# A change to a kernel

A Trainium2 kernel in raw Bass. Each change is traced through the code before it is run; then its result is given, and at the end why.

## The inputs

From the reference program:

~~~python
kernel_name = 'mk_audio_tower_d1_tok_audfeat2048_r4_40c506'
~~~

The reference program's inputs, by name, type and shape:

~~~text
x: float32 [64, 4096, 1]
L0_tok_W: float32 [512, 128]
L0_tok_b: float32 [512]
L0_attn_Wq: float32 [3, 512, 512]
L0_attn_Wk: float32 [3, 512, 512]
L0_attn_Wv: float32 [3, 512, 512]
L0_attn_fc_w: float32 [512, 512]
L0_attn_fc_b: float32 [512]
L0_ffn_gate_w: float32 [512, 8]
L0_ffn_w1: float32 [8, 512, 448]
L0_ffn_w2: float32 [8, 448, 512]
L0_ffn_w3: float32 [8, 512, 448]
L0_ffn_sw1: float32 [512, 448]
L0_ffn_sw2: float32 [448, 512]
L0_ffn_sw3: float32 [512, 448]
L0_ffn_expert_bias: float32 [8]
~~~

## The kernel

This version passes the check below. Parts that the changes do not touch are left out, as marked.

~~~python
import concourse.bass as bass
from concourse import mybir
from contextlib import ExitStack
BATCH, SAMPLES = 64, 4096
PATCH, STRIDE = 128, 64
SEQ = (SAMPLES - PATCH) // STRIDE + 1
PAD_SEQ = 64
DIM, HEADS, HID, EXPERTS, TOPK = 512, 3, 448, 8, 2
P, LOG_P = 128, 7
TOKENS = BATCH * PAD_SEQ
# ... lines 11 to 23 stand in the diff
        def sb(name, shape, dt=f32):
            return ctx.enter_context(nc.sbuf_tensor(name, shape, dt))
# ... lines 26 to 110 stand in the diff
        z, prob, choice, iota_e, eq, oh1, oh2, M, incl, pos = (te() for _ in range(10))
        tmp = te()
# ... lines 113 to 117 left out
        totals, ntiles, ends, starts = (words(EXPERTS) for _ in range(4))
# ... lines 119 to 130 left out
        te_sum = words(SLOT_TILES, parts=1)
        bank = [ctx.enter_context(nc.psum_tensor(f"bank{i}", [P, DIM], f32)) for i in range(8)]
# ... lines 133 to 138 stand in the diff
        s_issue = sem("s_issue")
        s_const = sem("s_const")
        s_pc = sem("s_pc")
        s_dv = sem("s_dv")
# ... lines 143 to 167 stand in the diff
        def _(sp):
            sp.dma_start(A_T[:, :, 0:PATCH], tokW.rearrange("(k p) q -> p k q", p=P)).then_inc(s_tok, 16)
            with nc.allow_non_contiguous_dma(reason="512 words of bias, one in a channel's partition"):
                sp.dma_start(A_T[:, :, PATCH:A1], tokb.rearrange("(k p a) -> p k a", p=P, a=1)).then_inc(s_tok, 16)
            for m, w in enumerate((WqT, WkT, WvT)):
                for h in range(HEADS):
# ... lines 174 to 196 stand in the diff
            def link(ins):
                n[0] += 1
                ins.then_inc(s_pc, 1)
                pool.wait_ge(s_pc, n[0])
# ... lines 201 to 207 left out
            link(nc.gpsimd.memset(neg_half[:], -0.5))
# ... lines 209 to 222 stand in the diff
                pool.dma_start(patches[:, 0:PATCH], patch_rows(i * P, P)).then_inc(s_patch, 16)
            pool.dma_start(patches[:, 0:PATCH], patch_rows(0, P)).then_inc(s_patch, 16)
            def stores(i):
                pool.wait_ge(T["t_acc"], i + 1)
                pool.dma_start(out_t[bass.ds(i, 1)].rearrange("a p d -> (a p) d"), acc[:]).then_inc(s_accst, 16)
            def store_xn(i):
                pool.wait_ge(T["t_xn"], i + 1)
                pool.dma_start(xn_t[bass.ds(i, 1)].rearrange("a p d -> (a p) d"), xn[:]).then_inc(s_xnst, 16)
            def powers(i):
                pool.wait_ge(T["t_vare"], i + 1)
                nc.gpsimd.tensor_tensor(rstd[:], varsum[:], neg_half[:], ALU.pow).then_inc(T["t_rstd"], 1)
# ... lines 234 to 288 left out
                nc.gpsimd.tensor_copy(score[c][:], slot_score[:, bass.ds(j, 1)]).then_inc(R["e_idx"], 1)
# ... lines 290 to 297 left out
                nc.gpsimd.tensor_copy(s_idx[:], slot_idx[:, bass.ds(j, 1)]).then_inc(R["e_sidx"], 1)
# ... lines 299 to 319 left out
        def _(act_e):
            A = nc.scalar.activation
            for n in range(3 * HEADS * KT):
                act_e.wait_ge(s_wa, n + 1)
                A(qkvA[:, n // KT, n % KT, :], bank[n % 8][:, 0:A1], ACT.Copy).then_inc(s_wae, 1)
            for h in range(HEADS):
                act_e.wait_ge(s_gf, h + 1)
                b = 4 * (h % 2)
                A(GT[:, h, :], bank[b][:, 0:P], ACT.Copy)
# ... lines 329 to 351 stand in the diff
                    act_e.wait_ge(T["t_nmx"], a + 1)
                    for h in range(HEADS):
                        ins = A(ex[:, h, :], s2[:, h, :], ACT.Exp, bias=nmx[:, h:h + 1], scale=rscale[:, 0:1],
# ... lines 355 to 365 stand in the diff
                    act_e.wait_ge(T["t_xn"], a + 1)
                    if ffn:
                        act_e.wait_ge(T["t_acc"], a)
                    A(h2[:], bank[4][:], ACT.Copy).then_inc(T["t_h2sb"], 1)
            act_e.wait_ge(s_const, 1)
# ... lines 371 to 377 left out
            act_e.wait_ge(r_ez, 1)
            A(prob[:], z[:], ACT.Exp).then_inc(r_exp, 1)
# ... lines 380 to 386 stand in the diff
                act_e.wait_ge(R["e_idx"], j + 1)
                act_e.wait_ge(R["e_act"], j)
# ... lines 389 to 395 stand in the diff
            h_out(0)
# ... lines 397 to 407 left out
        def _(dve):
            V = nc.vector
            n = [0]
            def link(ins):
                n[0] += 1
                ins.then_inc(s_dv, 1)
                dve.wait_ge(s_dv, n[0])
# ... lines 415 to 418 left out
            V.tensor_tensor(bc2[:].unsqueeze(2), A_T[:, :, PATCH:A1], A_T[:, :, PATCH:A1], ALU.mult).then_inc(s_cen, 1)
            dve.wait_ge(s_sps, 1)
            V.tensor_scalar(S[:], bank[1][:, 0:A1], 1.0 / DIM, None, ALU.mult)
# ... lines 422 to 436 stand in the diff
                    V.tensor_scalar(varsum[:], varsum[:], s00e[:, 0:1], None, ALU.add).then_inc(T["t_vare"], 1)
                    dve.wait_ge(T["t_rstd"], a + 1)
# ... lines 439 to 444 stand in the diff
                    dve.wait_ge(T["t_csb"], a + 1)
                    dve.wait_ge(T["t_scps"], a + 1)
                    step("t_s1", a, V.tensor_tensor(
                        s1[:], bank[2][:, 0:HEADS * PAD_SEQ].rearrange("p (h n) -> p h n", h=HEADS)[:, :, 0:SEQ],
                        c_sb[:].unsqueeze(2).broadcast_to([P, HEADS, SEQ]), ALU.add))
                    dve.wait_ge(T["t_rbc"], a + 1)
                    step("t_s2", a, V.tensor_tensor(
                        s2[:], s1[:], Rbc[:, 0:SEQ].unsqueeze(1).broadcast_to([P, HEADS, SEQ]), ALU.mult))
                    step("t_mx", a, V.reduce_max(mx[:], s2[:], axis=AX.X))
                    dve.wait_ge(T["t_rm"], a + 1)
                    V.tensor_scalar(nmx[:], mx[:], rscale[:, 0:1], -1.0, ALU.mult, ALU.mult).then_inc(T["t_nmx"], 1)
                if ffn:
# ... lines 457 to 462 stand in the diff
                    step("t_winv", a, V.tensor_scalar(winv[:], winv[:], rmask[:, 0:1], None, ALU.mult))
# ... lines 464 to 468 left out
                if ffn:
                    dve.wait_ge(T["t_sact"], f + 1)
# ... lines 471 to 479 stand in the diff
                    dve.wait_ge(s_const, 1)
                    dve.wait_ge(T["t_stats"], a + 1)
                    step("t_aggr", a, V.bn_aggr(aggr[:], stats[:]))
                    V.tensor_scalar(var2[:], aggr[:, 1:2], EPS, None, ALU.add).then_inc(T["t_var2"], 1)
# ... lines 484 to 492 left out
                    V.tensor_tensor(acc[:], bank[5][:], h2[:], ALU.add).then_inc(T["t_acc"], 1)
# ... lines 494 to 533 left out
            link(V.tensor_scalar(totals[:], incl[:, TILES - 1, :], float(P - 1), None, ALU.add))
# ... lines 535 to 540 stand in the diff
            link(V.tensor_tensor(incl[:], incl[:], rank_ps, ALU.add))
# ... lines 542 to 553 left out
            link(V.tensor_tensor(te_cmp[:], iota_s[0:1, :].unsqueeze(2).broadcast_to([1, SLOT_TILES, EXPERTS]),
# ... lines 555 to 560 stand in the diff
                cols = bass.ds((2 * g + b) * CG, CG)
# ... lines 562 to 580 left out
            V.tensor_copy(slot_score[:], bank[2][:, SLOT_TILES:2 * SLOT_TILES]).then_inc(r_done, 1)
            def gate(t, c):
                j = 2 * t + c
                dve.wait_ge(R["e_gate"], j + 1)
                dve.wait_ge(R["e_h3ps"], j + 1)
                dve.wait_ge(R["e_htps"], j)
# ... lines 587 to 604 stand in the diff
            MM = nc.tensor.matmul
            pe.wait_ge(s_tok, 32)
            pe.wait_ge(s_const, 1)
# ... lines 608 to 617 left out
            for n in range(3 * HEADS * KT):
# ... lines 619 to 626 left out
                ins.then_inc(s_wa, 1)
            pe.wait_ge(s_wae, 3 * HEADS * KT)
            pe.wait_ge(s_fc, 16)
# ... lines 630 to 636 stand in the diff
                                      (bank[b + 1][0:1, 0:1], QA[:, :, P:A1], KA[:, :, P:A1]),
# ... lines 638 to 640 left out
                ins.then_inc(s_gf, 1)
# ... lines 642 to 651 stand in the diff
                nc.tensor.transpose(bank[0][:, 0:P], patches[:, 0:P], ident[:]).then_inc(T["t_pt"], 1)
# ... lines 653 to 662 stand in the diff
                        ins = nc.tensor.transpose(bank[7][:, k * P:(k + 1) * P], xn[:, k * P:(k + 1) * P], ident[:])
                    ins.then_inc(T["t_xtps"], 1)
                if attend:
                    for h in range(HEADS):
                        ins = MM(bank[1][:, h * P:(h + 1) * P], GT[:, h, :], PT[:], start=True, stop=True)
                    ins.then_inc(T["t_ups"], 1)
# ... lines 669 to 677 stand in the diff
                        q = slice(half * PAD_SEQ, (half + 1) * PAD_SEQ)
# ... lines 679 to 686 stand in the diff
                            ins = MM(bank[2][q, h * PAD_SEQ:(h + 1) * PAD_SEQ], U[:, h, q], PT[:, q],
# ... lines 688 to 701 stand in the diff
                       start=True, stop=True)
                    for h in range(HEADS):
                        ins = MM(bank[1][0:HEADS, HEADS * P:(HEADS + 1) * P], onehot_h[:, h, :], mixw[:, h, :],
# ... lines 705 to 728 stand in the diff
            with pe.Fori(1, TILES - 2) as i:
# ... lines 730 to 751 left out
            nc.tensor.transpose(bank[3][:, 0:P], ident[:], ident[:]).then_inc(r_list, 1)
            pe.wait_ge(r_done, 1)
# ... lines 754 to 797 stand in the diff
            with pe.Fori(1, SLOT_TILES // 2) as t:
                slot_tile(t, 0)
# ... lines 800 to 806 stand in the diff
    import concourse.bacc as bacc
# ... lines 808 to 820 stand in the diff
    args = [nc.dram_tensor(f"in_{n}", a.shape, mybir.dt.from_np(a.dtype), kind="ExternalInput").ap()
# ... lines 822 to 827 left out
~~~

## The check

Each version is built for the chip and then run in the instruction-level simulator with its race detector on. The run must end, and the outputs must be finite and agree with the reference within bounds. A version can fail by a data race, a semaphore race, a deadlock, NaN or inf, wrong values, a read of memory that it has not written, or a refusal by the build. The simulator fills memory that was never written with NaN and refuses most reads of bytes that still belong to an earlier tile.

## Change 1, to the kernel above

~~~diff
--- before.py
+++ after.py
@@ -11,13 +11,17 @@
 TILES = TOKENS // P
 KT = DIM // P
 HB = HID // KT
-SLOT_TILES = (TOKENS * TOPK + EXPERTS * (P - 1)) // P
+SLOT_TILES = (TOKENS * TOPK + TOPK * (P - 1) + (EXPERTS - TOPK) * P) // P
 assert SLOT_TILES % 2 == 1
 EPS = 1e-5
 A1 = PATCH + 1
-W_WORDS = 2 * KT * HID + KT * DIM
-def audio_tower(nc, x, tokWT, tokW, tokb, WqT, WkT, WvT, fcT, fcb, gate_w, w1, w2, w3, sw1, sw2, sw3, ebias, out):
-    f32, u32 = mybir.dt.float32, mybir.dt.uint32
+BLK = 2 * HID + DIM
+CHUNKS = EXPERTS * KT
+assert CHUNKS == TILES
+W_WORDS = KT * BLK
+GW = HID + EXPERTS
+def audio_tower(nc, x, tokWT, tokW, tokb, WqT, WkT, WvT, fcT, fcb, wpack, swpack, ebias, out):
+    f32, f32r, u32 = mybir.dt.float32, mybir.dt.float32r, mybir.dt.uint32
     ALU, ACT, AX = mybir.AluOpType, mybir.ActivationFunctionType, mybir.AxisListType
     ctx = ExitStack()
     with ctx:
@@ -26,85 +30,104 @@
         def sem(name):
             return ctx.enter_context(nc.semaphore(name))
         xn_dram = nc.dram_tensor("xn_rows", [TOKENS + P, DIM], f32, kind="Internal").ap()
-        experts = sb("experts", [P, EXPERTS * W_WORDS])
-        place = [0]
-        def words(n, *dims, parts=P):
-            a = place[0]
-            place[0] += n
-            assert place[0] <= EXPERTS * W_WORDS
-            v = experts[0:parts, a:a + n]
-            if len(dims) == 2:
-                v = v.rearrange("p (a b) -> p a b", a=dims[0])
-            if len(dims) == 3:
-                v = v.rearrange("p (a b c) -> p a b c", a=dims[0], b=dims[1])
-            return v
+        parts_dram = nc.dram_tensor("expert_parts", [CHUNKS, P, 2 * BLK], f32, kind="Internal").ap()
+        def words_of(tensor):
+            place = [0]
+            def words(n, *dims, parts=P):
+                a = place[0]
+                place[0] += n
+                assert place[0] <= tensor.shape[1], (place[0], tensor.shape)
+                v = tensor[0:parts, a:a + n]
+                if len(dims) == 2:
+                    v = v.rearrange("p (a b) -> p a b", a=dims[0])
+                if len(dims) == 3:
+                    v = v.rearrange("p (a b c) -> p a b c", a=dims[0], b=dims[1])
+                return v
+            return words
+        def both(name, shape, dt, name2, shape2, dt2, skip=0):
+            start = (nc.sbuf_base + 31) // 32 * 32
+            return sb(name, shape, dt), nc.alloc_sbuf_tensor_at(name2, shape2, dt2, offset=start + 4 * skip)
+        ring, fold = both("ring", [P, 2 * 2 * W_WORDS], f32r, "fold", [P, 2 * 2 * W_WORDS], f32)
+        words = words_of(fold)
         qkvT = words(3 * HEADS * KT * DIM, 3 * HEADS, KT, DIM)
         fcT_sb = words(KT * DIM, KT, DIM)
+        sw_raw = fold[:, 0:KT * GW + KT * HID + KT * DIM]
+        assert sw_raw.shape[1] <= HEADS * KT * DIM
+        FOLDED = 3 * HEADS * KT * A1 + KT * A1 + A1 + KT
+        cutting, blk_hl = both("cutting", [P, FOLDED], f32, "blk_hl", [P, 2, BLK], f32r, skip=BLK)
+        assert FOLDED >= 3 * BLK
+        words = words_of(cutting)
         qkvA = words(3 * HEADS * KT * A1, 3 * HEADS, KT, A1)
         A_T = words(KT * A1, KT, A1)
-        EARLY = 5
-        assert place[0] <= EARLY * W_WORDS - 2 * A1
         A_mean = words(A1)
         bc2 = words(KT)
-        place[0] = EARLY * W_WORDS
-        sw_sb = words(W_WORDS)
-        sw1_sb = sw_sb[:, 0:KT * HID].rearrange("p (k h) -> p k h", k=KT)
-        sw3_sb = sw_sb[:, KT * HID:2 * KT * HID].rearrange("p (k h) -> p k h", k=KT)
-        sw2_sb = sw_sb[0:HB, 2 * KT * HID:].rearrange("p (k d) -> p k d", k=KT)
-        F = words(HEADS * DIM, HEADS, DIM)
-        tokWT_sb = words(DIM)
-        tail = words(DIM, parts=HEADS + 2)
+        blk_raw = cutting[:, 0:BLK]
+        SW_WORDS = KT * GW + KT * HID + KT * DIM
+        shared, scratch = both("shared", [P, 2 * SW_WORDS], f32r, "scratch", [P, 2 * SW_WORDS], f32)
+        def shared_part(half):
+            o = half * SW_WORDS
+            return (shared[:, o:o + KT * GW].rearrange("p (k h) -> p k h", k=KT),
+                    shared[:, o + KT * GW:o + KT * (GW + HID)].rearrange("p (k h) -> p k h", k=KT),
+                    shared[0:HB, o + KT * (GW + HID):o + SW_WORDS].rearrange("p (k d) -> p k d", k=KT))
+        sw1g_hl, sw3_hl, sw2_hl = zip(shared_part(0), shared_part(1))
+        F_hl = sb("F_hl", [P, 2, HEADS, DIM], f32r)
+        tokWT_hl = sb("tokWT_hl", [P, 2, DIM], f32r)
+        TAIL = HEADS + 2
+        tail = sb("tail", [64 + TAIL, DIM], f32r)
+        y0 = sb("y0", [64 + TAIL, P], f32r)
+        small = sb("small", [P, 3 * P + A1 + 3 * HEADS + 1 + 2 * A1 + P + 4 + 2 * P + 64 + 5 * HEADS + 10 + 9 + 1 + 64 + P + 8])
+        words = words_of(small)
         GT = words(HEADS * P, HEADS, P)
         g_row = words(HEADS)
         g_col = words(HEADS)
         g00 = words(HEADS, parts=1)
+        g00_bc = words(HEADS)
         S = words(A1)
         s00e = words(1)
-        gw_sb = words(KT * EXPERTS, KT, EXPERTS)
         patches = words(A1)
         dots = words(A1)
         PT = words(P)
-        U = words(HEADS * P, HEADS, P)
         varsum, rstd, rscale, rmask = words(1), words(1), words(1), words(1)
         diag = words(P)
         c_sb = words(HEADS)
         Rbc = words(PAD_SEQ)
-        s1 = words(HEADS * SEQ, HEADS, SEQ)
-        s2 = words(HEADS * SEQ, HEADS, SEQ)
         mx, nmx, esum, winv = words(HEADS), words(HEADS), words(HEADS), words(HEADS)
-        ex = words(HEADS * SEQ, HEADS, SEQ)
-        mixw = words(HEADS * P, HEADS, P)
-        YT = words(HEADS * P, HEADS, P)
-        y0 = words(P, parts=HEADS + 2)
-        h2 = words(DIM)
         stats, aggr, var2, rstd2 = words(6), words(2), words(1), words(1)
         neg_half = words(1)
-        xn = words(DIM)
-        xnT = words(DIM, KT, P)
-        gate_t = words(HID)
-        act = words(HID)
-        hT = words(KT * P, KT, P)
-        acc = words(DIM)
         onehot_h = words(HEADS * HEADS, HEADS, HEADS)
         mask = words(1)
         ones1 = words(PAD_SEQ)
         ones_row = words(P, parts=1)
+        PT_hl = sb("PT_hl", [P, 2, P], f32r)
+        U = sb("U", [P, HEADS, P])
+        s1 = sb("s1", [P, HEADS, SEQ])
+        s2 = s1
+        ex = sb("ex", [P, HEADS, SEQ])
+        mixw = sb("mixw", [P, HEADS, P])
+        YT_hl = sb("YT_hl", [P, 2, HEADS, P], f32r)
+        h2 = sb("h2", [P, DIM])
+        xn = sb("xn", [P, DIM])
+        xnT_hl = sb("xnT_hl", [P, 2, KT, P], f32r)
+        gate_t = sb("gate_t", [P, HID])
+        act = sb("act", [P, HID])
+        hT_hl = sb("hT_hl", [P, 2, KT, P], f32r)
+        acc = sb("acc", [P, DIM])
+        tail_raw = acc[0:TAIL, :]
+        tokWT_raw = xn
         ident = sb("ident", [P, P])
         ones = sb("ones", [P, P])
         logits = sb("logits", [P, TILES, EXPERTS])
         slot_idx = sb("slot_idx", [P, SLOT_TILES], u32)
         slot_score = sb("slot_score", [P, SLOT_TILES])
         tile_expert = sb("tile_expert", [1, SLOT_TILES], u32)
+        tile_half = sb("tile_half", [1, SLOT_TILES], u32)
+        first_tile = sb("first_tile", [1, EXPERTS], u32)
         g_idx = [sb(f"g_idx{c}", [P, 1], u32) for c in range(2)]
         s_idx = sb("s_idx", [P, 1], u32)
         score = [sb(f"score{c}", [P, 1]) for c in range(2)]
-        xg = [sb(f"xg{c}", [P, DIM]) for c in range(2)]
-        xgT = sb("xgT", [P, KT, P])
-        rgate = sb("rgate", [P, HID])
-        ract = sb("ract", [P, HID])
-        rhT = sb("rhT", [P, KT, P])
-        y_sb = sb("y_sb", [P, DIM])
-        place[0] = EARLY * W_WORDS
+        xg = [xn, h2]
+        xgT_hl, rgate, ract, rhT_hl, y_sb = xnT_hl, gate_t, act, hT_hl, acc
+        words = words_of(scratch)
         TE = TILES * EXPERTS
         def te():
             return words(TE, TILES, EXPERTS)
@@ -133,6 +156,10 @@
         s_tok, s_fc = sem("s_tok"), sem("s_fc")
         s_qkv = [sem(f"s_qkv{m}") for m in range(3 * HEADS)]
         s_bload, s_patch, s_plast = sem("s_bload"), sem("s_patch"), sem("s_plast")
+        s_sw = sem("s_sw")
+        s_raw, s_cut = sem("s_raw"), sem("s_cut")
+        c_hi, c_lo = sem("c_hi"), sem("c_lo")
+        w_hi, w_lo, w_F = sem("w_hi"), sem("w_lo"), sem("w_F")
         s_expert = sem("s_expert")
         s_zrow, s_xnst, s_accst = sem("s_zrow"), sem("s_xnst"), sem("s_accst")
         s_gather, s_scatter = [sem(f"s_gather{c}") for c in range(2)], sem("s_scatter")
@@ -143,25 +170,19 @@
         s_mean, s_cen, s_sps = sem("s_mean"), sem("s_cen"), sem("s_sps")
         s_bc2, s_ssb, s_wa, s_wae, s_gf, s_gfe = (sem(n) for n in ("s_bc2", "s_ssb", "s_wa", "s_wae", "s_gf", "s_gfe"))
         s_f128, s_folded = sem("s_f128"), sem("s_folded")
-        names = ("t_vare t_var2 t_tanh t_pt t_ptsb t_sps t_cps t_ups t_var t_rstd t_diag t_usb t_csb t_rps t_rbc t_scps t_s1 t_s2 t_mx t_nmx "
+        names = ("t_vare t_var2 t_tanh t_ptlo t_ylo t_xlo t_hlo t_pt t_ptsb t_sps t_cps t_ups t_var t_rstd t_diag t_usb t_csb t_rps t_rbc t_scps t_s1 t_s2 t_mx t_nmx "
                  "t_exp t_rm t_esi t_winv t_mixw t_yps t_ysb t_h2ps t_stats t_aggr t_rstd2 t_xn t_h2sb t_xtps t_xtsb "
-                 "t_gps t_lg t_h1ps t_h3ps t_sact t_act t_htps t_htsb t_ops t_acc").split()
+                 "t_lg t_h1ps t_h3ps t_sact t_act t_htps t_htsb t_ops t_acc").split()
         T = {n: sem(n) for n in names}
         r_exp, r_ez, r_M, r_rank, r_oh, r_ohused, r_list, r_done = (
             sem(n) for n in ("r_exp", "r_ez", "r_M", "r_rank", "r_oh", "r_ohused", "r_list", "r_done"))
-        names = "e_idx e_sidx e_xps e_xsb e_h1ps e_h3ps e_gate e_act e_htps e_htsb e_yps e_ysb".split()
+        names = "e_idx e_sidx e_xps e_xsb e_h1ps e_h3ps e_gate e_act e_htps e_htsb e_yps e_ysb e_xlo e_hlo".split()
         R = {n: sem(n) for n in names}
         block = ctx.enter_context(nc.Block())
-        w1_d = w1.rearrange("e (k p) h -> e p k h", p=P)
-        w3_d = w3.rearrange("e (k p) h -> e p k h", p=P)
-        w2_d = w2.rearrange("e (k p) d -> e p k d", p=HB)
         out_t = out[0:TOKENS, :].rearrange("(t p) d -> t p d", p=P)
         xn_t = xn_dram[0:TOKENS, :].rearrange("(t p) d -> t p d", p=P)
-        def expert_view(e):
-            o = e * W_WORDS
-            return (experts[:, o:o + KT * HID].rearrange("p (k h) -> p k h", k=KT),
-                    experts[:, o + KT * HID:o + 2 * KT * HID].rearrange("p (k h) -> p k h", k=KT),
-                    experts[0:HB, o + 2 * KT * HID:o + W_WORDS].rearrange("p (k d) -> p k d", k=KT))
+        def part(hl, half):
+            return hl[:, half].bitcast(f32)
         def patch_rows(row, n):
             return bass.AP(tensor=x.tensor, offset=row * STRIDE, ap=[[STRIDE, n], [1, PATCH]])
         @block.sync
@@ -174,23 +195,34 @@
                     sp.dma_start(qkvT[:, m * HEADS + h], w[h].rearrange("(k p) d -> p k d", p=P)).then_inc(
                         s_qkv[m * HEADS + h], 16)
             sp.dma_start(fcT_sb[:], fcT.rearrange("(k p) o -> p k o", p=P)).then_inc(s_fc, 16)
-            sp.dma_start(tokWT_sb[:], tokWT[:, :]).then_inc(s_bload, 16)
-            sp.dma_start(tail[HEADS:HEADS + 1, :], tokb.rearrange("(a d) -> a d", a=1)).then_inc(s_bload, 16)
-            sp.dma_start(tail[HEADS + 1:HEADS + 2, :], fcb.rearrange("(a d) -> a d", a=1)).then_inc(s_bload, 16)
-            sp.dma_start(gw_sb[:], gate_w.rearrange("(k p) e -> p k e", p=P)).then_inc(s_bload, 16)
-            sp.dma_start(sw1_sb, sw1.rearrange("(k p) h -> p k h", p=P)).then_inc(s_bload, 16)
-            sp.dma_start(sw3_sb, sw3.rearrange("(k p) h -> p k h", p=P)).then_inc(s_bload, 16)
-            sp.dma_start(sw2_sb, sw2.rearrange("(k p) d -> p k d", p=HB)).then_inc(s_bload, 16)
+            sp.dma_start(tokWT_raw[:], tokWT[:, :]).then_inc(s_bload, 16)
+            sp.dma_start(tail_raw[HEADS:HEADS + 1, :], tokb.rearrange("(a d) -> a d", a=1)).then_inc(s_bload, 16)
+            sp.dma_start(tail_raw[HEADS + 1:TAIL, :], fcb.rearrange("(a d) -> a d", a=1)).then_inc(s_bload, 16)
+            sp.wait_ge(s_wa, HEADS * KT)
+            sp.dma_start(sw_raw, swpack[:, :]).then_inc(s_sw, 16)
             sp.wait_ge(s_folded, 1)
-            for e in range(EARLY):
-                for dst, src in zip(expert_view(e), (w1_d[e], w3_d[e], w2_d[e])):
-                    sp.dma_start(dst, src).then_inc(s_expert, 16)
-                sp.wait_ge(s_expert, 48 * (e + 1))
+            sp.wait_ge(w_lo, 3)
+            sp.dma_start(blk_raw, wpack[0]).then_inc(s_raw, 16)
+            def parts_out(i):
+                sp.wait_ge(c_lo, i + 1)
+                sp.dma_start(parts_dram[bass.ds(i, 1)].rearrange("a p w -> (a p) w"),
+                             blk_hl[:].bitcast(f32).rearrange("p h w -> p (h w)")).then_inc(s_cut, 16)
+            with sp.Fori(0, CHUNKS - 1) as i:
+                parts_out(i)
+                sp.dma_start(blk_raw, wpack[bass.ds(i + 1, 1)].rearrange("a p w -> (a p) w")).then_inc(s_raw, 16)
+            parts_out(CHUNKS - 1)
+            sp.wait_ge(s_cut, 16 * CHUNKS)
+            def load_expert(e):
+                o = (e % 2) * 2 * W_WORDS
+                sp.dma_start(ring[:, o:o + 2 * W_WORDS].bitcast(f32).rearrange("p (k w) -> p k w", k=KT),
+                             parts_dram[e * KT:(e + 1) * KT].rearrange("k p w -> p k w")).then_inc(s_expert, 16)
+                sp.wait_ge(s_expert, 16 * (e + 1))
+            load_expert(0)
+            load_expert(1)
             sp.wait_ge(r_done, 1)
-            for e in range(EARLY, EXPERTS):
-                for dst, src in zip(expert_view(e), (w1_d[e], w3_d[e], w2_d[e])):
-                    sp.dma_start(dst, src).then_inc(s_expert, 16)
-                sp.wait_ge(s_expert, 48 * (e + 1))
+            for e in range(2, EXPERTS):
+                sp.wait_ge(R["e_yps"], sp.value_load(first_tile[0:1, e - 1:e], min_val=1, max_val=SLOT_TILES + 1))
+                load_expert(e)
         @block.gpsimd
         def _(pool):
             n = [0]
@@ -209,14 +241,18 @@
             link(nc.gpsimd.memset(onehot_h[:], 0.0))
             for h in range(HEADS):
                 link(nc.gpsimd.memset(onehot_h[:, h, h:h + 1], 1.0))
-            link(nc.gpsimd.memset(y0[:], 1.0))
+            link(nc.gpsimd.memset(y0[:].bitcast(f32), 0.0))
+            link(nc.gpsimd.memset(y0[0:TAIL, :].bitcast(f32), 1.0))
+            link(nc.gpsimd.memset(y0[32:32 + TAIL, :].bitcast(f32), 1.0))
+            link(nc.gpsimd.memset(tail[:].bitcast(f32), 0.0))
+            link(nc.gpsimd.memset(hT_hl[:].bitcast(f32), 0.0))
             link(nc.gpsimd.memset(mask[:], 1.0))
             for spare in (PAD_SEQ - 1, P - 1):
                 link(nc.gpsimd.affine_select(out=mask[:], in_=mask[:], compare_op=ALU.not_equal, fill=0.0,
                                              base=-spare, pattern=[[0, 1]], channel_multiplier=1))
-            link(nc.gpsimd.memset(y_sb[:], 0.0))
-            pool.dma_start(xn_dram[TOKENS:TOKENS + P, :], y_sb[:]).then_inc(s_zrow, 16)
-            pool.dma_start(out[TOKENS:TOKENS + P, :], y_sb[:]).then_inc(s_zrow, 16)
+            link(nc.gpsimd.memset(h2[:], 0.0))
+            pool.dma_start(xn_dram[TOKENS:TOKENS + P, :], h2[:]).then_inc(s_zrow, 16)
+            pool.dma_start(out[TOKENS:TOKENS + P, :], h2[:]).then_inc(s_zrow, 16)
             pool.wait_ge(s_zrow, 32)
             nc.gpsimd.memset(ones1[:], 1.0).then_inc(s_const, 1)
             def load_patches(i):
@@ -329,23 +365,36 @@
                 A(g_row[:, h:h + 1], bank[b][:, P:A1], ACT.Copy)
                 A(g_col[:, h:h + 1], bank[b][:, 256:257], ACT.Copy)
                 A(g00[0:1, h:h + 1], bank[b + 1][0:1, 0:1], ACT.Copy)
-                A(F[:, h, :], bank[b + 2][:], ACT.Copy, scale=1.0 / HEADS).then_inc(s_gfe, 1)
+                A(F_hl[:, 0, h, :], bank[b + 2][:], ACT.Copy, scale=1.0 / HEADS).then_inc(s_gfe, 1)
+            act_e.wait_ge(s_sw, 16)
+            A(shared[:, 0:SW_WORDS], sw_raw, ACT.Copy).then_inc(w_hi, 1)
+            act_e.wait_ge(s_bload, 16 * 3)
+            A(tokWT_hl[:, 0, :], tokWT_raw[:], ACT.Copy).then_inc(w_hi, 1)
             act_e.wait_ge(s_f128, 1)
-            A(tail[0:HEADS, :], bank[3][0:HEADS, :], ACT.Copy, scale=1.0 / HEADS).then_inc(s_folded, 1)
+            A(g00_bc[:], bank[7][:, 0:HEADS], ACT.Copy)
+            A(tail_raw[0:HEADS, :], bank[3][0:HEADS, :], ACT.Copy, scale=1.0 / HEADS).then_inc(s_folded, 1)
+            act_e.wait_ge(s_folded, 1)
+            act_e.wait_ge(s_const, 1)
+            A(tail[0:TAIL, :], tail_raw, ACT.Copy)
+            A(tail[64:64 + TAIL, :], tail_raw, ACT.Copy).then_inc(w_hi, 1)
             def patches_out(a):
                 act_e.wait_ge(T["t_pt"], a + 1)
-                A(PT[:], bank[0][:, 0:P], ACT.Copy).then_inc(T["t_ptsb"], 1)
+                A(PT[:], bank[0][:, 0:P], ACT.Copy)
+                A(PT_hl[:, 0, :], bank[0][:, 0:P], ACT.Copy).then_inc(T["t_ptsb"], 1)
             def token_tile(i, attend, ffn, more=True):
                 a, f = i + 1, i
                 if ffn:
                     act_e.wait_ge(T["t_xtps"], f + 1)
-                    A(xnT[:], bank[7][:].rearrange("p (k t) -> p k t", k=KT), ACT.Copy).then_inc(T["t_xtsb"], 1)
+                    A(xnT_hl[:, 0], bank[7][:].rearrange("p (k t) -> p k t", k=KT), ACT.Copy).then_inc(T["t_xtsb"], 1)
                 if attend:
                     act_e.wait_ge(T["t_ups"], a + 1)
                     for h in range(HEADS):
                         ins = A(U[:, h, :], bank[1][:, h * P:(h + 1) * P], ACT.Identity, bias=g_col[:, h:h + 1])
                     ins.then_inc(T["t_usb"], 1)
                 if ffn:
+                    act_e.wait_ge(s_raw, 16 * (f + 1))
+                    act_e.wait_ge(s_cut, 16 * f)
+                    A(blk_hl[:, 0, :], blk_raw, ACT.Copy).then_inc(c_hi, 1)
                     act_e.wait_ge(T["t_h1ps"], f + 1)
                     A(gate_t[:], bank[5][:, 0:HID], ACT.Tanh, scale=0.5).then_inc(T["t_tanh"], 1)
                 if attend:
@@ -355,11 +404,13 @@
                                 accum_out=esum[:, h:h + 1])
                     ins.then_inc(T["t_exp"], 1)
                     act_e.wait_ge(T["t_yps"], a + 1)
-                    A(YT[:], bank[3][:, 0:HEADS * P].rearrange("p (h t) -> p h t", h=HEADS), ACT.Copy)
-                    A(y0[0:HEADS, :], bank[1][0:HEADS, HEADS * P:(HEADS + 1) * P], ACT.Copy).then_inc(T["t_ysb"], 1)
+                    A(YT_hl[:, 0], bank[3][:, 0:HEADS * P].rearrange("p (h t) -> p h t", h=HEADS), ACT.Copy)
+                    for q in (0, 32):
+                        ins = A(y0[q:q + HEADS, :], bank[1][0:HEADS, HEADS * P:(HEADS + 1) * P], ACT.Copy)
+                    ins.then_inc(T["t_ysb"], 1)
                 if ffn:
                     act_e.wait_ge(T["t_htps"], f + 1)
-                    A(hT[0:HB], bank[3][0:HB, :].rearrange("p (k t) -> p k t", k=KT), ACT.Copy).then_inc(T["t_htsb"], 1)
+                    A(hT_hl[0:HB, 0], bank[3][0:HB, :].rearrange("p (k t) -> p k t", k=KT), ACT.Copy).then_inc(T["t_htsb"], 1)
                 if attend:
                     if more:
                         patches_out(a + 1)
@@ -380,7 +431,8 @@
             def x_out(j):
                 act_e.wait_ge(R["e_xps"], j + 1)
                 act_e.wait_ge(R["e_h3ps"], j)
-                A(xgT[:], bank[0][:].rearrange("p (k t) -> p k t", k=KT), ACT.Copy).then_inc(R["e_xsb"], 1)
+                act_e.wait_ge(R["e_xlo"], j)
+                A(xgT_hl[:, 0], bank[0][:].rearrange("p (k t) -> p k t", k=KT), ACT.Copy).then_inc(R["e_xsb"], 1)
             def silu(t, c):
                 j = 2 * t + c
                 act_e.wait_ge(R["e_h1ps"], j + 1)
@@ -389,7 +441,8 @@
                 A(rgate[:], bank[1][:, 0:HID], ACT.Silu, scale=score[c][:, 0:1]).then_inc(R["e_gate"], 1)
             def h_out(j):
                 act_e.wait_ge(R["e_htps"], j + 1)
-                A(rhT[0:HB], bank[3][0:HB, :].rearrange("p (k t) -> p k t", k=KT), ACT.Copy).then_inc(R["e_htsb"], 1)
+                act_e.wait_ge(R["e_hlo"], j)
+                A(rhT_hl[0:HB, 0], bank[3][0:HB, :].rearrange("p (k t) -> p k t", k=KT), ACT.Copy).then_inc(R["e_htsb"], 1)
             x_out(0)
             silu(0, 0)
             x_out(1)
@@ -422,15 +475,29 @@
             V.tensor_scalar(s00e[:], bank[2][:, 0:1], EPS, None, ALU.add).then_inc(s_ssb, 1)
             dve.wait_ge(s_ssb, 1)
             dve.wait_ge(s_const, 1)
+            for h in range(HEADS):
+                dve.wait_ge(s_gfe, h + 1)
+                V.scalar_tensor_tensor(out=F_hl[:, 1, h, :], in0=bank[4 * (h % 2) + 2][:], scalar=1.0 / HEADS,
+                                       in1=part(F_hl, 0)[:, h, :], op0=ALU.mult, op1=ALU.subtract).then_inc(w_F, 1)
+            dve.wait_ge(w_hi, 1)
+            V.tensor_tensor(shared[:, SW_WORDS:], sw_raw, shared[:, 0:SW_WORDS].bitcast(f32),
+                            ALU.subtract).then_inc(w_lo, 1)
+            dve.wait_ge(w_hi, 2)
+            V.tensor_tensor(tokWT_hl[:, 1, :], tokWT_raw[:], part(tokWT_hl, 0), ALU.subtract).then_inc(w_lo, 1)
+            dve.wait_ge(w_hi, 3)
+            V.tensor_tensor(tail[32:32 + TAIL, :], tail_raw, tail[0:TAIL, :].bitcast(f32), ALU.subtract).then_inc(w_lo, 1)
+            dve.wait_ge(w_lo, 3)
             def token_tile(i, attend, ffn):
                 a, f = i + 1, i
                 def step(name, at, ins):
                     ins.then_inc(T[name], 1)
                     dve.wait_ge(T[name], at + 1)
                 if attend:
+                    dve.wait_ge(T["t_ptsb"], a + 1)
+                    V.tensor_tensor(PT_hl[:, 1, :], bank[0][:, 0:P], part(PT_hl, 0), ALU.subtract).then_inc(T["t_ptlo"], 1)
                     dve.wait_ge(T["t_sps"], a + 1)
                     dve.wait_ge(T["t_cps"], a + 1)
-                    V.tensor_copy(c_sb[:], bank[0][:, 384:384 + HEADS]).then_inc(T["t_csb"], 1)
+                    V.tensor_tensor(c_sb[:], bank[0][:, 384:384 + HEADS], g00_bc[:], ALU.add).then_inc(T["t_csb"], 1)
                     step("t_var", a, V.tensor_tensor_reduce(out=dots[:], in0=bank[0][:, P:P + A1], in1=patches[:],
                                                             scale=1.0, scalar=0.0, op0=ALU.mult, op1=ALU.add,
                                                             accum_out=varsum[:]))
@@ -439,6 +506,10 @@
                     V.tensor_scalar(diag[:], ident[:], rstd[:, 0:1], None, ALU.mult).then_inc(T["t_diag"], 1)
                     V.tensor_scalar(rscale[:], rstd[:], float(DIM) ** -0.5, None, ALU.mult)
                     V.tensor_tensor(rmask[:], rstd[:], mask[:], ALU.mult).then_inc(T["t_rm"], 1)
+                if ffn:
+                    dve.wait_ge(T["t_xtsb"], f + 1)
+                    V.tensor_tensor(xnT_hl[:, 1], bank[7][:].rearrange("p (k t) -> p k t", k=KT), part(xnT_hl, 0),
+                                    ALU.subtract).then_inc(T["t_xlo"], 1)
                 if attend:
                     dve.wait_ge(T["t_rps"], a + 1)
                     V.tensor_copy(Rbc[:], bank[0][:, 448:448 + PAD_SEQ]).then_inc(T["t_rbc"], 1)
@@ -457,6 +528,8 @@
                     dve.wait_ge(T["t_tanh"], f + 1)
                     V.scalar_tensor_tensor(out=act[:], in0=gate_t[:], scalar=1.0, in1=bank[5][:, 0:HID],
                                            op0=ALU.add, op1=ALU.mult).then_inc(T["t_sact"], 1)
+                    V.tensor_copy(logits[:, bass.ds(f, 1), :].rearrange("p a e -> p (a e)"),
+                                  bank[5][:, HID:GW]).then_inc(T["t_lg"], 1)
                 if attend:
                     dve.wait_ge(T["t_exp"], a + 1)
                     step("t_esi", a, V.reciprocal(winv[:], esum[:]))
@@ -471,9 +544,18 @@
                     dve.wait_ge(T["t_h3ps"], f + 1)
                     V.scalar_tensor_tensor(out=act[:], in0=bank[6][:, 0:HID], scalar=0.5, in1=act[:],
                                            op0=ALU.mult, op1=ALU.mult).then_inc(T["t_act"], 1)
-                    dve.wait_ge(T["t_gps"], f + 1)
-                    V.tensor_copy(logits[:, bass.ds(f, 1), :].rearrange("p a e -> p (a e)"),
-                                  bank[2][:, 256:256 + EXPERTS]).then_inc(T["t_lg"], 1)
+                    dve.wait_ge(c_hi, f + 1)
+                    V.tensor_tensor(blk_hl[:, 1, :], blk_raw, part(blk_hl, 0), ALU.subtract).then_inc(c_lo, 1)
+                if attend:
+                    dve.wait_ge(T["t_ysb"], a + 1)
+                    V.tensor_tensor(YT_hl[:, 1], bank[3][:, 0:HEADS * P].rearrange("p (h t) -> p h t", h=HEADS),
+                                    part(YT_hl, 0), ALU.subtract)
+                    V.tensor_tensor(y0[64:64 + HEADS, :], bank[1][0:HEADS, HEADS * P:(HEADS + 1) * P],
+                                    y0[0:HEADS, :].bitcast(f32), ALU.subtract).then_inc(T["t_ylo"], 1)
+                if ffn:
+                    dve.wait_ge(T["t_htsb"], f + 1)
+                    V.tensor_tensor(hT_hl[0:HB, 1], bank[3][0:HB, :].rearrange("p (k t) -> p k t", k=KT),
+                                    hT_hl[0:HB, 0].bitcast(f32), ALU.subtract).then_inc(T["t_hlo"], 1)
                 if attend:
                     dve.wait_ge(T["t_h2ps"], a + 1)
                     V.bn_stats(stats[:], bank[4][:]).then_inc(T["t_stats"], 1)
@@ -535,6 +617,7 @@
             link(V.tensor_copy(int_e[:], totals[:]))
             link(V.tensor_scalar(int_e[:], int_e[:], LOG_P, None, ALU.logical_shift_right))
             link(V.tensor_copy(ntiles[:], int_e[:]))
+            link(V.tensor_scalar(ntiles[:], ntiles[:], 1.0, None, ALU.max))
             link(V.tensor_tensor_scan(ends[:], z[:, 0, :], ntiles[:], 0.0, ALU.mult, ALU.add))
             link(V.tensor_tensor(starts[:], ends[:], ntiles[:], ALU.subtract))
             link(V.tensor_tensor(incl[:], incl[:], tmp[:], ALU.subtract))
@@ -555,6 +638,8 @@
                                  ends[0:1, :].unsqueeze(1).broadcast_to([1, SLOT_TILES, EXPERTS]), ALU.is_ge))
             link(V.reduce_sum(te_sum[:], te_cmp[:], axis=AX.X))
             link(V.tensor_scalar(tile_expert[:], te_sum[:], float(EXPERTS - 1), None, ALU.min))
+            link(V.tensor_scalar(tile_half[:], tile_expert[:], 1, None, ALU.bitwise_and))
+            link(V.tensor_scalar(first_tile[:], starts[0:1, :], 1.0, None, ALU.add))
             lowf = low[:].rearrange("p k t -> p (k t)")
             hif, valf, probf = (v[:].rearrange("p k t -> p (k t)") for v in (hi, val, prob_k))
             def onehot_rows(g, b):
@@ -587,18 +672,34 @@
                 V.scalar_tensor_tensor(out=ract[:], in0=bank[2][:, 0:HID], scalar=score[c][:, 0:1], in1=rgate[:],
                                        op0=ALU.mult, op1=ALU.mult).then_inc(R["e_act"], 1)
             def y_out(j):
-                dve.wait_ge(R["e_yps"], j + 1)
+                dve.wait_ge(R["e_yps"], j + 2)
                 dve.wait_ge(s_scatter, 16 * j)
                 V.tensor_copy(y_sb[:], bank[4][:]).then_inc(R["e_ysb"], 1)
+            def x_lo(j):
+                dve.wait_ge(R["e_xsb"], j + 1)
+                V.tensor_tensor(xgT_hl[:, 1], bank[0][:].rearrange("p (k t) -> p k t", k=KT), part(xgT_hl, 0),
+                                ALU.subtract).then_inc(R["e_xlo"], 1)
+            def h_lo(j):
+                dve.wait_ge(R["e_htsb"], j + 1)
+                V.tensor_tensor(rhT_hl[0:HB, 1], bank[3][0:HB, :].rearrange("p (k t) -> p k t", k=KT),
+                                rhT_hl[0:HB, 0].bitcast(f32), ALU.subtract).then_inc(R["e_hlo"], 1)
+            x_lo(0)
             gate(0, 0)
+            x_lo(1)
+            h_lo(0)
             gate(0, 1)
+            x_lo(2)
             y_out(0)
             with dve.Fori(1, SLOT_TILES // 2) as t:
                 for c in range(2):
+                    h_lo(2 * t + c - 1)
                     gate(t, c)
+                    x_lo(2 * t + c + 1)
                     y_out(2 * t + c - 1)
+            h_lo(SLOT_TILES - 2)
             gate(SLOT_TILES // 2, 0)
             y_out(SLOT_TILES - 2)
+            h_lo(SLOT_TILES - 1)
             y_out(SLOT_TILES - 1)
         @block.tensor
         def _(pe):
@@ -630,7 +731,7 @@
             for h in range(HEADS):
                 QA, KA, VA = qkvA[:, h], qkvA[:, HEADS + h], qkvA[:, 2 * HEADS + h]
                 if h >= 2:
-                    pe.wait_ge(s_gfe, h - 1)
+                    pe.wait_ge(w_F, h - 1)
                 b = 4 * (h % 2)
                 for dst, lhs, rhs in ((bank[b][:, 0:A1], KA[:, :, 0:P], QA[:, :, :]),
                                       (bank[b][:, 256:257], QA[:, :, 0:P], KA[:, :, P:A1]),
@@ -642,10 +743,18 @@
             for k in range(KT):
                 ins = MM(bank[3][0:HEADS, :], qkvA[:, 2 * HEADS:3 * HEADS, k, P], fcT_sb[:, k, :],
                          start=k == 0, stop=k == KT - 1)
-            ins.then_inc(s_f128, 1)
             pe.wait_ge(s_gfe, HEADS)
-            pe.wait_ge(s_folded, 1)
-            pe.wait_ge(s_bload, 16 * 7)
+            MM(bank[7][:, 0:HEADS], ones_row[0:1, :], g00[0:1, :], start=True, stop=True).then_inc(s_f128, 1)
+            pe.wait_ge(w_F, HEADS)
+            pe.wait_ge(w_lo, 3)
+            def products(dst, pairs, lo_ready, start=True, stop=True):
+                for n, (x, w) in enumerate(pairs):
+                    MM(dst, x[0], w[0], start=start and n == 0, stop=False)
+                    MM(dst, x[0], w[1], start=False, stop=False)
+                lo_ready()
+                for n, (x, w) in enumerate(pairs):
+                    ins = MM(dst, x[1], w[0], start=False, stop=stop and n == len(pairs) - 1)
+                return ins
             def transpose_patches(a):
                 pe.wait_ge(s_patch, 16 * a + 16)
                 pe.wait_ge(T["t_rbc"], a)
@@ -653,10 +762,9 @@
             def token_tile(i, attend, ffn, more=True):
                 a, f = i + 1, i
                 if attend:
-                    pe.wait_ge(T["t_ptsb"], a + 1)
+                    pe.wait_ge(T["t_ptlo"], a + 1)
                     MM(bank[0][:, P:P + A1], PT[:], S[:], start=True, stop=True).then_inc(T["t_sps"], 1)
-                    MM(bank[0][:, 384:384 + HEADS], PT[:], g_row[:], start=True, stop=False)
-                    MM(bank[0][:, 384:384 + HEADS], ones_row[0:1, :], g00[0:1, :], start=False, stop=True).then_inc(T["t_cps"], 1)
+                    MM(bank[0][:, 384:384 + HEADS], PT[:], g_row[:], start=True, stop=True).then_inc(T["t_cps"], 1)
                 if ffn:
                     pe.wait_ge(T["t_xn"], f + 1)
                     for k in range(KT):
@@ -669,9 +777,9 @@
                 if ffn:
                     pe.wait_ge(T["t_xtsb"], f + 1)
                     pe.wait_ge(T["t_acc"], f)
-                    for k in range(KT):
-                        ins = MM(bank[5][:, 0:HID], xnT[:, k, :], sw1_sb[:, k, :], start=k == 0, stop=k == KT - 1)
-                    ins.then_inc(T["t_h1ps"], 1)
+                    x_parts = [(xnT_hl[:, 0, k, :], xnT_hl[:, 1, k, :]) for k in range(KT)]
+                    products(bank[5][:, 0:GW], [(x_parts[k], [w[:, k, :] for w in sw1g_hl]) for k in range(KT)],
+                             lambda: pe.wait_ge(T["t_xlo"], f + 1)).then_inc(T["t_h1ps"], 1)
                 if attend:
                     pe.wait_ge(T["t_diag"], a + 1)
                     for half in range(2):
@@ -679,8 +787,6 @@
                         ins = MM(bank[0][q, 448:448 + PAD_SEQ], ones1[:], diag[:, q], start=True, stop=True)
                     ins.then_inc(T["t_rps"], 1)
                     pe.wait_ge(T["t_usb"], a + 1)
-                    if ffn:
-                        pe.wait_ge(T["t_lg"], f)
                     for h in range(HEADS):
                         for half in range(2):
                             q = slice(half * PAD_SEQ, (half + 1) * PAD_SEQ)
@@ -688,14 +794,8 @@
                                      start=True, stop=True)
                     ins.then_inc(T["t_scps"], 1)
                 if ffn:
-                    for k in range(KT):
-                        ins = MM(bank[6][:, 0:HID], xnT[:, k, :], sw3_sb[:, k, :], start=k == 0, stop=k == KT - 1)
-                    ins.then_inc(T["t_h3ps"], 1)
-                    if attend:
-                        pe.wait_ge(T["t_s1"], a + 1)
-                    for k in range(KT):
-                        ins = MM(bank[2][:, 256:256 + EXPERTS], xnT[:, k, :], gw_sb[:, k, :], start=k == 0, stop=k == KT - 1)
-                    ins.then_inc(T["t_gps"], 1)
+                    products(bank[6][:, 0:HID], [(x_parts[k], [w[:, k, :] for w in sw3_hl]) for k in range(KT)],
+                             lambda: None).then_inc(T["t_h3ps"], 1)
                 if attend:
                     pe.wait_ge(T["t_mixw"], a + 1)
                     MM(bank[3][:, 0:HEADS * P], patches[:, 0:P], mixw[:].rearrange("p h t -> p (h t)"),
@@ -705,24 +805,26 @@
                                  start=h == 0, stop=h == HEADS - 1)
                     ins.then_inc(T["t_yps"], 1)
                     pe.wait_ge(T["t_h2sb"], a)
-                    MM(bank[4][:], PT[:], tokWT_sb[:], start=True, stop=False)
-                    pe.wait_ge(T["t_ysb"], a + 1)
+                    products(bank[4][:], [([PT_hl[:, n, :] for n in range(2)], [tokWT_hl[:, n, :] for n in range(2)])],
+                             lambda: None, stop=False)
+                    pe.wait_ge(T["t_ylo"], a + 1)
                 if ffn:
                     pe.wait_ge(T["t_act"], f + 1)
                     for k in range(KT):
                         ins = nc.tensor.transpose(bank[3][0:HB, k * P:(k + 1) * P], act[:, k * HB:(k + 1) * HB], ident[:])
                     ins.then_inc(T["t_htps"], 1)
                 if attend:
-                    for h in range(HEADS):
-                        MM(bank[4][:], YT[:, h, :], F[:, h, :], start=False, stop=False)
-                    MM(bank[4][:], y0[0:HEADS + 2, :], tail[:], start=False, stop=True).then_inc(T["t_h2ps"], 1)
+                    products(bank[4][:], [([YT_hl[:, n, h, :] for n in range(2)], [F_hl[:, n, h, :] for n in range(2)])
+                                          for h in range(HEADS)], lambda: None, start=False, stop=False)
+                    MM(bank[4][:], y0[:], tail[:], start=False, stop=True).then_inc(T["t_h2ps"], 1)
                     if more:
                         transpose_patches(a + 1)
                 if ffn:
                     pe.wait_ge(T["t_htsb"], f + 1)
-                    for k in range(KT):
-                        ins = MM(bank[5][:], hT[0:HB, k, :], sw2_sb[:, k, :], start=k == 0, stop=k == KT - 1)
-                    ins.then_inc(T["t_ops"], 1)
+                    pe.wait_ge(T["t_lg"], f + 1)
+                    products(bank[5][:], [([hT_hl[0:HB, n, k, :] for n in range(2)], [w[:, k, :] for w in sw2_hl])
+                                          for k in range(KT)],
+                             lambda: pe.wait_ge(T["t_hlo"], f + 1)).then_inc(T["t_ops"], 1)
             transpose_patches(0)
             token_tile(-1, True, False)
             token_tile(0, True, True)
@@ -754,44 +856,48 @@
             def transpose_rows(t, c):
                 j = 2 * t + c
                 pe.wait_ge(s_gather[c], 16 * t + 16)
-                pe.wait_ge(R["e_xsb"], j)
+                pe.wait_ge(R["e_xlo"], j)
                 for k in range(KT):
                     ins = nc.tensor.transpose(bank[0][:, k * P:(k + 1) * P], xg[c][:, k * P:(k + 1) * P], ident[:])
                 ins.then_inc(R["e_xps"], 1)
-            def up(j, e, third, dst, done):
-                for k in range(KT):
-                    o = e * W_WORDS + (third * KT + k) * HID
-                    ins = MM(dst[:, 0:HID], xgT[:, k, :], experts[:, bass.ds(o, HID)], start=k == 0, stop=k == KT - 1)
-                ins.then_inc(done, 1)
+            def weights(half, k, offset, n, parts=P):
+                o = half * (2 * W_WORDS) + k * 2 * BLK + offset
+                return [ring[0:parts, bass.ds(o + m * BLK, n)] for m in range(2)]
+            def up(j, half, offset, dst, done):
+                products(dst[:, 0:HID], [([xgT_hl[:, n, k, :] for n in range(2)], weights(half, k, offset, HID))
+                                         for k in range(KT)],
+                         lambda: pe.wait_ge(R["e_xlo"], j + 1)).then_inc(done, 1)
             def transpose_hidden(j):
                 pe.wait_ge(R["e_act"], j + 1)
+                pe.wait_ge(R["e_hlo"], j)
                 for k in range(KT):
                     ins = nc.tensor.transpose(bank[3][0:HB, k * P:(k + 1) * P], ract[:, k * HB:(k + 1) * HB], ident[:])
                 ins.then_inc(R["e_htps"], 1)
-            def down(j, e):
+            def down(j, half):
                 pe.wait_ge(R["e_htsb"], j + 1)
                 pe.wait_ge(R["e_ysb"], j)
-                for k in range(KT):
-                    o = e * W_WORDS + 2 * KT * HID + k * DIM
-                    ins = MM(bank[4][:], rhT[0:HB, k, :], experts[0:HB, bass.ds(o, DIM)], start=k == 0, stop=k == KT - 1)
-                ins.then_inc(R["e_yps"], 1)
-            def expert_of(j):
-                return pe.value_load(tile_expert[0:1, bass.ds(j, 1)], min_val=0, max_val=EXPERTS - 1)
+                products(bank[4][:], [([rhT_hl[0:HB, n, k, :] for n in range(2)], weights(half, k, 2 * HID, DIM, parts=HB))
+                                      for k in range(KT)],
+                         lambda: pe.wait_ge(R["e_hlo"], j + 1)).then_inc(R["e_yps"], 1)
+            def half_of(j):
+                return pe.value_load(tile_half[0:1, bass.ds(j, 1)], min_val=0, max_val=1)
             def slot_tile(t, c, before=True, after=True):
                 j = 2 * t + c
-                e = expert_of(j)
-                pe.wait_ge(s_expert, 48 * e + 48)
+                e = pe.value_load(tile_expert[0:1, bass.ds(j, 1)], min_val=0, max_val=EXPERTS - 1)
+                half = half_of(j)
+                pe.wait_ge(s_expert, 16 * e + 16)
                 pe.wait_ge(R["e_xsb"], j + 1)
                 if before:
                     pe.wait_ge(R["e_act"], j)
-                up(j, e, 0, bank[1], R["e_h1ps"])
+                up(j, half, 0, bank[1], R["e_h1ps"])
                 if before:
                     transpose_hidden(j - 1)
-                up(j, e, 1, bank[2], R["e_h3ps"])
+                up(j, half, HID, bank[2], R["e_h3ps"])
                 if after:
                     transpose_rows(t + c, 1 - c)
                 if before:
-                    down(j - 1, expert_of(j - 1))
+                    down(j - 1, half_of(j - 1))
+            nc.tensor.transpose(bank[4][:, 0:P], ident[:], ident[:]).then_inc(R["e_yps"], 1)
             transpose_rows(0, 0)
             slot_tile(0, 0, before=False)
             slot_tile(0, 1)
@@ -800,7 +906,7 @@
                 slot_tile(t, 1)
             slot_tile(SLOT_TILES // 2, 0, after=False)
             transpose_hidden(SLOT_TILES - 1)
-            down(SLOT_TILES - 1, expert_of(SLOT_TILES - 1))
+            down(SLOT_TILES - 1, half_of(SLOT_TILES - 1))
 def kernel(x, L0_tok_W, L0_tok_b, L0_attn_Wq, L0_attn_Wk, L0_attn_Wv, L0_attn_fc_w, L0_attn_fc_b, L0_ffn_gate_w,
            L0_ffn_w1, L0_ffn_w2, L0_ffn_w3, L0_ffn_sw1, L0_ffn_sw2, L0_ffn_sw3, L0_ffn_expert_bias):
     import numpy as np
@@ -808,13 +914,25 @@
     from concourse.bass_utils import run_bass_kernel_spmd
     def t(a):
         return np.ascontiguousarray(np.swapaxes(np.asarray(a), -1, -2))
+    w1, w2, w3 = (np.asarray(w) for w in (L0_ffn_w1, L0_ffn_w2, L0_ffn_w3))
+    wpack = np.zeros((EXPERTS, KT, P, BLK), w1.dtype)
+    wpack[..., 0:HID] = w1.reshape(EXPERTS, KT, P, HID)
+    wpack[..., HID:2 * HID] = w3.reshape(EXPERTS, KT, P, HID)
+    wpack[:, :, 0:HB, 2 * HID:] = w2.reshape(EXPERTS, KT, HB, DIM)
+    wpack = wpack.reshape(CHUNKS, P, BLK)
+    swpack = np.zeros((P, KT * (GW + HID + DIM)), w1.dtype)
+    up = swpack[:, 0:KT * GW].reshape(P, KT, GW)
+    up[..., 0:HID] = np.asarray(L0_ffn_sw1).reshape(KT, P, HID).transpose(1, 0, 2)
+    up[..., HID:] = np.asarray(L0_ffn_gate_w).reshape(KT, P, EXPERTS).transpose(1, 0, 2)
+    swpack[:, 0:KT * GW] = up.reshape(P, KT * GW)
+    swpack[:, KT * GW:KT * (GW + HID)] = np.asarray(L0_ffn_sw3).reshape(KT, P, HID).transpose(1, 0, 2).reshape(P, KT * HID)
+    swpack[0:HB, KT * (GW + HID):] = np.asarray(L0_ffn_sw2).reshape(KT, HB, DIM).transpose(1, 0, 2).reshape(HB, KT * DIM)
     arrays = {
         "x": np.ascontiguousarray(np.asarray(x).reshape(-1)),
         "tokWT": t(L0_tok_W), "tokW": np.asarray(L0_tok_W), "tokb": np.asarray(L0_tok_b),
         "WqT": t(L0_attn_Wq), "WkT": t(L0_attn_Wk), "WvT": t(L0_attn_Wv), "fcT": t(L0_attn_fc_w),
-        "fcb": np.asarray(L0_attn_fc_b), "gate_w": np.asarray(L0_ffn_gate_w),
-        "w1": np.asarray(L0_ffn_w1), "w2": np.asarray(L0_ffn_w2), "w3": np.asarray(L0_ffn_w3),
-        "sw1": np.asarray(L0_ffn_sw1), "sw2": np.asarray(L0_ffn_sw2), "sw3": np.asarray(L0_ffn_sw3),
+        "fcb": np.asarray(L0_attn_fc_b),
+        "wpack": wpack, "swpack": swpack,
         "ebias": np.asarray(L0_ffn_expert_bias),
     }
     nc = bacc.Bacc("TRN2", target_bir_lowering=False, num_devices=1)
~~~

### Trace

1. Hunks in order.
- Constants: SLOT_TILES formula, BLK=1408, CHUNKS=32, W_WORDS=5632, GW=456.
- Allocation: ring/fold, cutting/blk_hl and shared/scratch overlays; hi/lo float32r pairs; s2=s1; xg=[xn,h2]; y_sb=acc.
- Semaphores s_sw, s_raw, s_cut, c_hi, c_lo, w_hi, w_lo, w_F, t_*lo, e_xlo, e_hlo; t_gps removed.
- SP: loads, chunk loop, two-slot expert ring. Pool: memsets. ACT: hi copies. DVE: lo subtracts, ntiles max 1, tile_half, first_tile.
- PE: `products`, ring operands, dummy e_yps. Host: wpack, swpack.

2. Slots: the old formula gives 9208//128=71, the new one 9214//128=71, which is odd. An empty expert now costs 128 and a nonempty one at most 127 of padding; at least two are nonempty, so 71 tiles bound the sum.

3. Space, bytes. ring 90112, cutting 21184, shared 45312, F_hl 12288, tokWT_hl 4096, tail 2048, y0 512, small 5888: 181440. PT_hl 1024, U 1536, s1 and ex 1536, mixw 1536, YT_hl 3072, h2 and xn 4096, xnT_hl 4096, gate_t and act 3584, hT_hl 4096, acc 2048: 208064. ident and ones 1024, logits 1024, four slot arrays 1152, small indices 192: 211456. With about 208 KiB usable this leaves about 1,400. `small` holds 1468 words and uses 1336. fold uses 20480 of 22528. scratch is 11328 words; the te() arrays take 2816, the rest is in left-out lines, so that assert cannot be totalled.

4. Does sw_raw overwrite live qkvT? It is 5664 words, below the 6144 of the Q heads. `sp.wait_ge(s_wa, HEADS * KT)` is 12 groups, exactly n//KT = 0..2. Closed. blk_raw lies over qkvA and waits s_folded, which follows s_f128, the MM after the last qkvA read; matmuls complete in program order.

5. Setup chain. ACT w_hi 1, 2, 3; DVE w_lo 1, 2, 3; PE waits w_lo 3. tail_raw is acc, tokWT_raw is xn; both are read before any tile, as DVE waits w_lo 3. ACT waits s_const before writing tail after Pool's memset. g00_bc is written by ACT ahead of w_hi 3, on which DVE waits. bank[7] is rewritten only after w_lo 3. Bank reuse at h=2 waits w_F 1: DVE has read bank[2] and it waited s_gfe 1.

6. Tail product: y0 rows 0..4 hi × tail hi, rows 32..36 hi × tail lo, rows 64..66 lo × tail hi, rows 67..68 zero. Other rows are zero on both sides. Starts are 0/32/64; DVE's SBUF inputs start at partition 0. Values come out right.

7. Chunk loop. i=0: s_raw 16, ACT hi (s_cut 0), c_hi 1, DVE lo, c_lo 1, SP stores and loads chunk 1. f=1: ACT waits s_raw 32 and s_cut 16, so blk_hl is stored before it is rewritten; blk_raw is refilled only after c_lo, past both readers. f=31 gives c_lo 32, s_cut 512. Each semaphore has one DMA outstanding. The loads of parts_dram wait for 512. No gap.

8. Token tile, order of waits (a=i+1, f=i). PE: ptlo a, xn f, xtsb, xlo, diag, usb, h3, mixw, ylo, act, h2ps, htsb, lg, hlo. DVE: ptlo, var, xlo, rbc, s1, sact, lg, mixw, act, c_lo, ylo, hlo, stats. xlo needs only xtsb; rps follows h1ps, which needs xlo, issued earlier on DVE. htps needs act and ylo, both earlier than the htsb wait. No cycle appears. The bank 3 hand-over from YT to hT is closed by the ylo wait; hT to the next YT by the hlo wait; bank 7 by xlo.

9. Removed `pe.wait_ge(T["t_lg"], f)` and t_s1 waits: router logits moved from bank[2] to bank[5][:, 448:456]. bank[5] is overwritten by the down product only after `pe.wait_ge(T["t_lg"], f + 1)`. Next scores in bank[2] follow the mixw wait, later than s1 on DVE. Closed. s2=s1 in place: DVE rewrites s1 only after t_exp of the previous tile.

10. The bank[4] group opens with start only at the first hi MM, and later products pass start=False; no other group uses bank[4].

11. Expert ring. Before e≥2 SP waits e_yps ≥ starts[e-1]+1. The dummy gives 1, down(j) makes j+2, so the wait is met after down(starts[e-1]-1), the last tile of expert e-2. Could it lock? PE at j=starts[e] needs down(starts[e-1]-1), issued in slot_tile(starts[e-1]); ntiles≥1 makes that ≤ j-1. Closed by `V.tensor_scalar(ntiles[:], ntiles[:], 1.0, None, ALU.max)`. first_tile is linked before r_done. down(j-1) reads its own half through half_of(j-1).

12. Ring layout: load places k at k*2816, hi then lo; weights() uses k*2*BLK + m*BLK + offset. The w2 rows are 0..111. It matches wpack and CHUNKS = e*KT+k.

13. Slot pipeline. DVE: x_lo0, gate0, x_lo1, h_lo0, gate1, x_lo2, y_out0. PE tile 1 needs e_xlo 2 (DVE after gate0), then transpose_hidden(0), then up2; ACT has `x_out(1)` then `h_out(0)`. h_lo0 therefore precedes gate1 safely. Middle t=10,c=0: h_lo19, gate20, x_lo21, y_out19. Last: the loop ends with x_lo70, y_out68; then h_lo69, gate70, y_out69, h_lo70, y_out70. All counts are met. y_out waits j+2, consistent with the dummy. Transposes into bank 0 wait e_xlo, into bank 3 e_hlo.

14. Does y_sb=acc race with the last out store? The lines for it are left out. In the passing kernel acc lay in the experts region that experts 5..7 overwrote right after r_done, so the last acc store was already ordered before r_done, and y_out follows r_done through PE. The same holds for xn and h2. Routing scratch over shared weights replaces the same overlay over sw_sb.

15. Legality: float32r tensors are written by ACT/DVE as float32r; memsets and DMAs use a float32 bitcast. The Trainium skill says a float32r DMA destination casts; bitcasting avoids this. The Trainium skill does not say whether the builder wants DMA-loaded float32r matmul operands rounded by their producer.

16. Forecast: no fault found. The riskiest access is SP overwriting a ring half, closed by the first_tile wait; residual risk lies in the scratch total and float32r rules. A pass is expected.

Verdict before the run: it passes the check (chance of passing: 76 in 100).

### Result

The version passed the check.

## Why change 1 passed

A near version deadlocked:

~~~text
DeadlockException: Deadlock detected!
simulate(): machine quiescent with 6 timeline(s) still parked — deadlock:
  Core 0: PE waits for SP, SP waits for PE.
  The program has branches, so an instruction said to be still to come may never run.
  Core 0: PE is stuck at I-2637 (RegisterAlu, just before kernel.py:751): s_expert (Sem122) is 64 and must be >= 128. SP I-137 (DMACopy, kernel.py:217) would add 16, but SP is stuck at it; 3 more instructions would add to it.
[cut]
~~~

From that version to this one:

~~~diff
--- before.py
+++ after.py
@@ -12,5 +12,5 @@
 KT = DIM // P
 HB = HID // KT
-SLOT_TILES = (TOKENS * TOPK + EXPERTS * (P - 1)) // P
+SLOT_TILES = (TOKENS * TOPK + TOPK * (P - 1) + (EXPERTS - TOPK) * P) // P
 assert SLOT_TILES % 2 == 1
 EPS = 1e-5
@@ -618,4 +618,5 @@
             link(V.tensor_scalar(int_e[:], int_e[:], LOG_P, None, ALU.logical_shift_right))
             link(V.tensor_copy(ntiles[:], int_e[:]))
+            link(V.tensor_scalar(ntiles[:], ntiles[:], 1.0, None, ALU.max))
             link(V.tensor_tensor_scan(ends[:], z[:, 0, :], ntiles[:], 0.0, ALU.mult, ALU.add))
             link(V.tensor_tensor(starts[:], ends[:], ntiles[:], ALU.subtract))
~~~

The riskiest place is the two-slot expert ring. `load_expert(e)` may overwrite a half only after `sp.wait_ge(R["e_yps"], ...first_tile[0:1, e - 1:e]...)`, that is after `down(starts[e-1]-1)`. PE issues that product inside `slot_tile(starts[e-1])`, behind its own wait `pe.wait_ge(s_expert, 16 * e + 16)`. The order is therefore live only if the expert of tile starts[e-1] is already loaded.

The near version shows the failure. PE needs `s_expert` at 128, so expert 7. SP has finished four loads (64) and is stuck at the next, which by the code is expert 4, waiting for starts[3]+1. PE cannot be past tile starts[3], yet that tile names expert 7, so experts 3 to 6 had no tiles. The message does not print these counts; they follow from the code and the two semaphore values.

`link(V.tensor_scalar(ntiles[:], ntiles[:], 1.0, None, ALU.max))` gives every expert a tile. A first tile of expert e then comes after starts[e-1], so the product SP waits for is issued at latest in the tile before. The new `SLOT_TILES` formula bounds the added tiles: 9214 // 128 = 71, and the old 9208 // 128 = 71 too, so the count did not change.

The trace in hindsight. The forecast was right. Step 11 decided it: it asked whether the ring could lock, named the needed `down`, and closed it with the `ALU.max` line; step 2 closed the tile bound. The near run confirms that cause.

One step is false. Step 10: "no other group uses bank[4]". The fold at h=1 uses `bank[b]` with b=4, the first products use `bank[n % 8]`, and `down` opens its own group in `bank[4]`; none interleaves with the token-tile group.

The byte total of step 3 recounts to 211456, leaving about 1,400. Step 3 left the scratch total open, and step 14 inferred the last stores' order from the earlier kernel with lines left out. Step 15 left the float32r operands open. The pass settles these for the build and the simulator only; a chip is not run.

To carry over. When resident weights become a small ring refilled on a consumer's progress count, check the case of an expert with no tiles: the refill may wait for work that the consumer issues only after that same refill. If empty experts are padded to one tile, recount the slot bound.
